# A change to a kernel

A Trainium2 kernel in raw Bass. Each change is traced through the code before it is run; then its result is given, and at the end why.

## The kernel

This version passes the check below. Parts that the changes do not touch are left out, as marked.

~~~python
from contextlib import ExitStack
import concourse.bass as bass
from concourse import mybir
F32 = mybir.dt.float32
BF16 = mybir.dt.bfloat16
I32 = mybir.dt.int32
ALU = mybir.AluOpType
ACT = mybir.ActivationFunctionType
AX = mybir.AxisListType.X
P = 128
EPS = 1e-5
NEG = -1e30
BAD_ROW = 1 << 20
class Chain:
    def __init__(self, eng, sem):
        self.eng, self.sem, self.n = eng, sem, 0
    def after(self, ins):
        ins.then_inc(self.sem, 1)
        self.n += 1
    def sync(self):
        self.eng.wait_ge(self.sem, self.n)
    def link(self, ins):
        self.after(ins)
        self.sync()
    def restart(self):
        self.sync()
        self.eng.sem_clear(self.sem)
        self.n = 0
def build(nc, d, out, sorted0, sorted1, ydram):
    B, S, C = d["L0_attn_x"].shape
    E = d["L0_ffn_router_w"].shape[0]
    F = d["L1_ffn_w1"].shape[2]
    NK = d["L0_attn_Wk"].shape[0]
    LAT = d["L1_attn_wgq"].shape[1]
    H, LH, HD, W, NL = 16, 8, 8, 32, 64
    T = S // P
    NT = B * T
    FC = F // P
    ROW = C + 2
# ... lines 40 to 42 left out
    NB = S // W
# ... lines 44 to 47 left out
    x_v = d["L0_attn_x"].rearrange("b (t p) c -> p (b t) c", p=P)
# ... lines 49 to 51 left out
    with ctx:
        def sb(name, shape, dt=F32):
            return ctx.enter_context(nc.sbuf_tensor(name, shape, dt))
        def sem(name):
# ... lines 56 to 62 stand in the diff
        mix0 = sb("mix0", [P, 2 * E * C])
        mix0_e = mix0[:, :].rearrange("p (e a c) -> p e a c", e=E, a=2)
        weT, eb_bc = mix0_e[:, :, 0, :], mix0_e[:, :, 1, :]
        pre_row = sb("pre_row", [P, ROW])[:, :]
        ident = sb("ident", [P, P])
        onesb = sb("onesb", [P, 512], BF16)
        lower = sb("lower", [P, P], BF16)
# ... lines 70 to 77 left out
        wqT = sb("wqT", [C, C])
        wkT = sb("wkT", [C, NK * C])
        wvT = sb("wvT", [C, NK, C])
        wog = sb("wog", [C, C])
# ... lines 82 to 95 stand in the diff
        wgq = sb("wgq", [C, LAT])
# ... lines 97 to 114 left out
        gate = sb("gate", [P, 2, NT])
# ... lines 116 to 126 left out
        st_all = sb("st_all", [P, NT, 6])
        mean = sb("mean", [P, NT])
        nq = sb("nq", [P, NT])
        st4 = sb("st4", [P, T, 6])
        mv4 = sb("mv4", [P, T, 2])
        rstd = sb("rstd", [P, NT])
        SPACE = 20620
        arena = sb("arena", [P, SPACE + E * F])
        w1 = arena[:, SPACE:SPACE + E * F].rearrange("p (e f) -> p e f", e=E)
        at, limit = [0], [SPACE]
        def start_views(n=0):
            at[0] = n
        def view(n, parts=P, dt=F32):
            a = arena[0:parts, at[0]:at[0] + n]
            at[0] += n
# ... lines 142 to 152 stand in the diff
        s_chain = sem("s_chain")
# ... lines 154 to 167 stand in the diff
        s_rex = sem("s_rex")
# ... lines 169 to 175 stand in the diff
            eng.sem_inc(s_alone, 1)
# ... lines 177 to 195 stand in the diff
                (raw[:, 5, :], d["L0_attn_Wo"]),
                (raw_r[:, 0, :], d["L0_ffn_router_w"]),
                (raw_r[:, 1, :], d["L1_ffn_gate_w"]),
                (raw_e, d["L0_ffn_expert_w"].rearrange("e o c -> o e c")),
                (raw_b, d["L1_ffn_b1"].rearrange("e (j f) -> (e j) f", f=P)),
# ... lines 201 to 217 stand in the diff
                (wq1[:, :], d["L1_attn_wq"]),
# ... lines 219 to 222 left out
                (wgv[:, :], d["L1_attn_wgv"]),
# ... lines 224 to 231 stand in the diff
            prefill(sorted1, s_pre[1])
        def setup_pool(g):
            ch = Chain(g, s_pool)
# ... lines 235 to 240 stand in the diff
            ch.after(g.memset(row_m[:, :], 1.0))
# ... lines 242 to 278 left out
            g.engine_nop().then_inc(s_const, 1)
        def setup_pe(pe):
# ... lines 281 to 321 stand in the diff
            v.wait_ge(s_const, 3)
            ch.link(v.tensor_reduce(head_m[:, :], block1[:, :].rearrange("p (g h) -> p h g", g=G), AX, ALU.add))
# ... lines 324 to 333 left out
            ch.restart()
        def batch(bt):
# ... lines 336 to 364 stand in the diff
                tiles = [i * 2 * T + t for t in range(2 * T)]
                if layer:
# ... lines 367 to 384 stand in the diff
                ch.link(v.tensor_tensor(rs, rs, rs, ALU.mult))
# ... lines 386 to 413 stand in the diff
            else:
                v.tensor_tensor(lg[:, :, :], src, rb_bc[:, :].unsqueeze(1).to_broadcast([P, NT, E]),
                                ALU.add).then_inc(s_lgu, 1)
# ... lines 417 to 470 stand in the diff
            ch = Chain(v, s_chain)
            nt = NT1 if layer else NT0
            v.wait_ge(s_lgu, layer + 1)
# ... lines 474 to 476 left out
            v.engine_nop().then_inc(s_rt, 1)
# ... lines 478 to 493 left out
            v.engine_nop().then_inc(s_rt, 1)
            v.wait_ge(s_rex, layer + 1)
            ch.link(v.tensor_reduce(den[:, :], ex[:, :, :], AX, ALU.add))
            ch.link(v.reciprocal(gate[:, 0, :], den[:, :]))
            if layer:
                ch.link(v.tensor_tensor(rc[:, :, :], ex[:, :, :], m2[:, :, :], ALU.mult))
# ... lines 500 to 507 stand in the diff
            while step < NT:
# ... lines 509 to 515 left out
            v.engine_nop().then_inc(s_rt, 1)
# ... lines 517 to 543 left out
        def routing_act(act, layer):
            act.wait_ge(s_rt, 3 * layer + 1)
            act.activation(ex[:, :, :], ra[:, :, :], ACT.Exp).then_inc(s_rex, 1)
# ... lines 547 to 557 stand in the diff
                                     in_=xr_all[:, t, :], in_offset=None, bounds_check=dst.shape[0] - 1,
                                     oob_is_err=False).then_inc(s_sc, 16)
# ... lines 560 to 565 left out
        a_uk = view(B * 2 * S)
# ... lines 567 to 580 stand in the diff
        a_bd = view(C)
# ... lines 582 to 598 stand in the diff
        (b_kh, b_g, b_gs, b_gt, b_gts, b_st, b_bd, b_out, b_ve, b_sq, b_rl, b_on, b_oTp, b_oTs, b_wo, b_w, b_xu) = (
            sem(n) for n in ("b_kh b_g b_gs b_gt b_gts b_st b_bd b_out b_ve b_sq b_rl b_on b_oTp b_oTs b_wo "
# ... lines 601 to 605 left out
        g_wl = [sem(f"g_wl{r}") for r in range(2)]
# ... lines 607 to 630 stand in the diff
                sp.wait_ge(g_idr, g - 1)
            sp.dma_start(g_x[g % 2], sorted0.rearrange("(n p) c -> p n c", p=P)[:, 4 * g:4 * g + 4, :]).then_inc(
                g_ld[g % 2], 16)
            if g >= 2:
                sp.wait_ge(g_yr, g)
            for j in range(4):
                e = sp.value_load(expert[0:1, 0, 4 * g + j:4 * g + j + 1], min_val=0, max_val=E - 1)
                sp.dma_start(g_w[g % 2][:, j, :, :].rearrange("p a c -> p (a c)"),
                             mix0_e[:, bass.ds(e, 1), :, :].rearrange("p o a c -> p (o a c)")).then_inc(
                    g_wl[g % 2], 16)
        def before(grp):
# ... lines 642 to 693 left out
                    bounds_check=ydram.shape[0] - 1, oob_is_err=False).then_inc(g_sc[r], 16)
# ... lines 695 to 709 stand in the diff
                pe.wait_ge(a_sqr, b + 1)
# ... lines 711 to 765 left out
        def state_pe(pe, three, two, one, grp):
# ... lines 767 to 785 left out
            if two:
# ... lines 787 to 795 stand in the diff
                group_pe_transposes(pe, grp)
# ... lines 797 to 805 stand in the diff
                pe.wait_ge(b_kh, b + 1)
                for k in range(NK):
# ... lines 808 to 898 left out
        def state_pool(g, three, two, one, grp):
            if three:
# ... lines 901 to 903 left out
                xb = x_all[:, bass.ds(b * T, T), :]
                g.tensor_tensor(xb, xb, a_w.rearrange("p (t c) -> p t c", t=T), ALU.add).then_inc(b_xu, 1)
            if before(grp):
                group_pool(g, before(grp))
# ... lines 908 to 924 stand in the diff
        f_y = [view(C) for _ in range(RING)]
# ... lines 926 to 1052 left out
        def y0_loads(sp):
            for r in range(2):
                sp.wait_ge(g_sc[r], 64 * (NGR // 2))
# ... lines 1056 to 1059 left out
        start_views()
# ... lines 1061 to 1067 stand in the diff
        c_gk = view(LH * NL).rearrange("p (h n) -> p h n", h=LH)
# ... lines 1069 to 1080 left out
        c_xp = view(2 * NL).rearrange("p (b n) -> p b n", b=2)
# ... lines 1082 to 1084 left out
        order = [n // 4 * 4 + (0, 2, 1, 3)[n % 4] for n in range(HB)]
# ... lines 1086 to 1111 left out
        c_prdy = [sem(f"c_prdy{n}") for n in range(2)]
# ... lines 1113 to 1119 stand in the diff
        def acc(name, bt):
            k = ACC.index(name) % 4
            return psum[:, k, :], c_rdy[k], c_free[k], acc_uses[name, bt[0]] + bt[1] * (2 * len(ACC) // 4)
# ... lines 1123 to 1126 left out
            return psum[:, 6 + u % 2, :], c_ordy[u % 2], c_ofree[u % 2], batch(bt) * 6 + (u // 2 + 1)
# ... lines 1128 to 1135 stand in the diff
# ... lines 1136 to 1146 left out
# ... lines 1147 to 1160 stand in the diff
            def begin(bank):
                o, rdy, free, n = bank
                pe.wait_ge(free, n)
                return o, rdy
# ... lines 1165 to 1181 stand in the diff
# ... lines 1182 to 1186 left out
                else:
                    w = dict(Q=wq1[:, :], K=wk1[:, :], gl=wgate[:, 0, :, :].rearrange("p h e -> p (h e)"),
                             gr=wgate[:, 1, :, :].rearrange("p h e -> p (h e)"))[name]
                    mm = pe.matmul(o, w, xT, start=True, stop=True)
                mm.then_inc(rdy, 1)
            def scores(u):
                o, rdy = begin(acc(f"S{u}", cur))
# ... lines 1194 to 1378 left out
        def attn1_dve(v, prev, cur, nxt):
            ch = Chain(v, s_chain)
            def bank(x):
                o, rdy, free, n = x
# ... lines 1383 to 1391 stand in the diff
                o, free = bank(pt_bank("GK", cur))
                v.tensor_tensor(c_gk[0:LAT, :, :], o[0:LAT, 0:NL].unsqueeze(1).to_broadcast([LAT, LH, NL]),
                                gk_m[:, 0:LH].unsqueeze(2).to_broadcast([LAT, LH, NL]), ALU.mult).then_inc(free, 1)
                v.wait_ge(free, pt_bank("GK", cur)[3] + 1)
                v.sem_inc(c_gkr, 1)
            def joined():
                o, free = bank(acc("remo", prev))
                v.scalar_tensor_tensor(out=c_cb, in0=c_tr, scalar=1.0, in1=o, op0=ALU.add,
                                       op1=ALU.mult).then_inc(free, 1)
                v.wait_ge(free, acc("remo", prev)[3] + 1)
                v.tensor_tensor(c_cb, c_cb, c_lg, ALU.add).then_inc(c_cbr, 1)
            def onto_stream():
                o, free = bank(acc("out", prev))
                xb = x_all[:, bass.ds(batch(prev) * T, T), :]
# ... lines 1406 to 1465 left out
            ch.restart()
# ... lines 1467 to 1473 stand in the diff
            stage(eng, (B - 1, 0), None, None)
        s_ids = sem("s_ids")
        def ids1(g):
            g.wait_ge(s_sc, 16 * NT * 2)
# ... lines 1478 to 1484 left out
# ... lines 1485 to 1491 stand in the diff
# ... lines 1492 to 1495 left out
            for b in range(B):
# ... lines 1497 to 1499 left out
                sp.dma_start(out_v[:, b * T:(b + 1) * T, :], x_all[:, b * T:(b + 1) * T, :]).then_inc(s_out, 16)
            sp.wait_ge(s_out, 16 * B)
        def last_act(act):
            with act.Fori(0, B // Z) as i:
                for r in range(Z):
                    b = i * Z + r
                    act.wait_ge(z_ld[r], (i + 1) * 32)
                    for t in range(T):
                        ins = act.activation(z_y[r][:, 0, t, :], z_y[r][:, 0, t, :], ACT.Copy,
                                             scale=gate[:, 0, bass.ds(b * T + t, 1)])
                    ins.then_inc(z_s, 1)
        def last_dve(v):
            ch = Chain(v, s_chain)
            with v.Fori(0, B // Z) as i:
                for r in range(Z):
                    b = i * Z + r
                    v.wait_ge(z_ld[r], (i + 1) * 32)
                    for t in range(T):
                        n = b * T + t
                        xt = x_all[:, bass.ds(n, 1), :].rearrange("p a c -> p (a c)")
# ... lines 1520 to 1525 left out
                    xb = x_all[:, bass.ds(b * T, T), :]
                    v.tensor_tensor(xb, xb, z_y[r][:, 0, :, :], ALU.add).then_inc(z_x, 1)
                    ch.restart()
# ... lines 1529 to 1546 stand in the diff
            last_sp(sp)
# ... lines 1548 to 1554 stand in the diff
# ... lines 1555 to 1558 left out
# ... lines 1559 to 1632 stand in the diff
# ... lines 1633 to 1636 left out
def kernel(**inputs):
# ... lines 1638 to 1647 left out
    rows = shape[0] * shape[1]
    experts = inputs["L0_ffn_router_w"].shape[0]
    out = nc.dram_tensor("out_0_dram", shape, F32, kind="ExternalOutput").ap()
    sorted0 = nc.dram_tensor("sorted0", (rows + experts * P, shape[2] + 2), F32, kind="Internal").ap()
# ... lines 1652 to 1656 left out
~~~

## The check

Each version is built for the chip and then run in the instruction-level simulator with its race detector on. The run must end, and the outputs must be finite and agree with the reference within bounds. A version can fail by a data race, a semaphore race, a deadlock, NaN or inf, wrong values, a read of memory that it has not written, or a refusal by the build. The simulator fills memory that was never written with NaN and refuses most reads of bytes that still belong to an earlier tile.

## Change 1, to the kernel above

~~~diff
--- before.py
+++ after.py
@@ -56,7 +56,7 @@
             return ctx.enter_context(nc.semaphore(name))
         x_all = sb("x_all", [P, NT, C])
         xr_all = sb("xr_all", [P, NT, ROW])
-        xnT_all = sb("xnT_all", [C, NT * P])
+        xnT_all = sb("xnT_all", [C, B * (W + S)])
         w2 = sb("w2", [P, E * FC, C])
         b1T = sb("b1T", [P, E * FC])
         b2_bc = sb("b2_bc", [P, E, C])
@@ -82,14 +82,13 @@
         woT = sb("woT", [C, C])
         rwT = sb("rwT", [C, 2, E])
         ones_row = sb("ones_row", [1, P])[:, :]
-        bo_bc = sb("bo_bc", [P, C])
         bv_bc = sb("bv_bc", [P, NK, C])
         rb_bc = sb("rb_bc", [P, E])
         lng = sb("lng", [C, 1])
         lnb = sb("lnb", [C, 1])
         bo_row = sb("bo_row", [1, C])
-        bparts = sb("bparts", [1, 3, 3 * C], BF16)
-        b3 = sb("b3", [P, 3 * C], BF16)
+        bparts = sb("bparts", [3, 3, 4 * C], BF16)
+        b3 = sb("b3", [P, 4 * C], BF16)
         wq1 = sb("wq1", [C, C])
         wk1 = sb("wk1", [C, C])
         wv1 = sb("wv1", [C, C])
@@ -142,11 +141,10 @@
             assert at[0] <= limit[0], at[0]
             return a if dt == F32 else a.bitcast(dt)
         psum = ctx.enter_context(nc.psum_tensor("psum", [P, 8, 512], F32))
-        s_x = sem("s_x")
+        s_x = [sem(f"s_x{b}") for b in range(B)]
         s_w = sem("s_w")
         s_w2 = sem("s_w2")
         s_w3 = sem("s_w3")
-        s_b3 = sem("s_b3")
         s_const = sem("s_const")
         s_pool = sem("s_pool")
         s_pre = [sem(f"s_pre{n}") for n in range(2)]
@@ -154,14 +152,15 @@
         s_achain = sem("s_achain")
         s_tr = sem("s_tr")
         s_trc = sem("s_trc")
-        s_split = sem("s_split")
+        s_bp = sem("s_bp")
+        s_setv = sem("s_setv")
+        s_seta = sem("s_seta")
         s_phase = sem("s_phase")
         s_xn = sem("s_xn")
         s_tp = sem("s_tp")
         s_xT = sem("s_xT")
         s_lgu = sem("s_lgu")
         s_lg = sem("s_lg")
-        s_cp = sem("s_cp")
         s_stat = sem("s_stat")
         s_root = sem("s_root")
         s_rt = sem("s_rt")
@@ -169,7 +168,6 @@
         s_rps = sem("s_rps")
         s_slot = sem("s_slot")
         s_sc = sem("s_sc")
-        s_bo = sem("s_bo")
         s_out = sem("s_out")
         s_alone = sem("s_alone")
         def alone(eng):
@@ -177,19 +175,24 @@
         def phase_end(eng, n):
             eng.drain().then_inc(s_phase, 1)
             eng.wait_ge(s_phase, 3 * n)
+        def xnT(b, lo=0, hi=S):
+            return xnT_all[:, b * (W + S) + W + lo:b * (W + S) + W + hi]
         start_views()
         raw = view(6 * C).rearrange("p (n c) -> p n c", n=6)
         raw_e = view(E * C).rearrange("p (n c) -> p n c", n=E)
         raw_r = view(2 * C, parts=E).rearrange("p (n c) -> p n c", n=2)
         raw_b = view(P, parts=E * FC)
-        brow = view(3 * C, parts=1)
-        bres = view(3 * C, parts=1)
+        brow = view(4 * C, parts=3)
+        bres = view(4 * C, parts=3)
         N_W = 15
         def load_list(eng, sem_, pairs):
             for dst, src in pairs:
                 eng.dma_start(dst, src).then_inc(sem_, 16)
-        def setup_loads(sp):
-            load_list(sp, s_w, [
+        def x_loads(sp):
+            for b in range(B):
+                sp.dma_start(x_all[:, b * T:(b + 1) * T, :], x_v[:, b * T:(b + 1) * T, :]).then_inc(s_x[b], 16)
+        def setup_loads(act):
+            load_list(act, s_w, [
                 (raw[:, 0, :], d["L0_attn_Wq"]),
                 (raw[:, 1:3, :], d["L0_attn_Wk"].rearrange("k o c -> o k c")),
                 (raw[:, 3:5, :], d["L0_attn_Wv"].rearrange("k o c -> o k c")),
@@ -201,17 +204,17 @@
                 (lng[:, :], d["L0_attn_ln_g"].rearrange("(c o) -> c o", o=1)),
                 (lnb[:, :], d["L0_attn_ln_b"].rearrange("(c o) -> c o", o=1)),
                 (bo_row[:, :], d["L0_attn_bo"].rearrange("(o c) -> o c", o=1)),
-                (brow[:, 0:C], d["L0_attn_bq"].rearrange("(o c) -> o c", o=1)),
-                (brow[:, C:3 * C], d["L0_attn_bk"].rearrange("(o k) c -> o (k c)", o=1)),
+                (brow[:, 0:C], d["L0_attn_bq"].partition_broadcast(3)),
+                (brow[:, C:3 * C], d["L0_attn_bk"].rearrange("k c -> (k c)").partition_broadcast(3)),
                 (bv_bc[:, :, :], d["L0_attn_bv"].partition_broadcast(P)),
                 (rb_bc[:, :], d["L0_ffn_router_b"].partition_broadcast(P))])
-            for b in range(B):
-                sp.dma_start(x_all[:, b * T:(b + 1) * T, :], x_v[:, b * T:(b + 1) * T, :]).then_inc(s_x, 16)
         N_W2 = 11
         def late_loads(sp):
             def prefill(dst, sem_):
                 v = dst.rearrange("(n p) c -> p n c", p=P)
                 sp.dma_start(v, pre_row.unsqueeze(1).to_broadcast([P, dst.shape[0] // P, ROW])).then_inc(sem_, 16)
+            sp.wait_ge(s_const, 2)
+            prefill(sorted0, s_pre[0])
             load_list(sp, s_w2, [
                 (glr[:, 0, :], d["L1_attn_gate_local_w"].rearrange("h e -> (h e)").partition_broadcast(P)),
                 (glr[:, 1, :], d["L1_attn_gate_remote_w"].rearrange("h e -> (h e)").partition_broadcast(P)),
@@ -224,8 +227,6 @@
                 (rout[:, :], d["L1_attn_r_out_w"]),
                 (wout[:, :], d["L1_attn_w_out"]),
                 (eb_bc, d["L0_ffn_expert_b"].partition_broadcast(P))])
-            sp.wait_ge(s_const, 2)
-            prefill(sorted0, s_pre[0])
             load_list(sp, s_w3, [
                 (w2[:, :, :], d["L1_ffn_w2"].rearrange("e (j f) h -> f (e j) h", f=P)),
                 (b2_bc[:, :, :], d["L1_ffn_b2"].partition_broadcast(P))])
@@ -235,6 +236,8 @@
             ch.after(g.memset(ident[:, :], 0.0))
             ch.after(g.memset(onesb[:, :], 1.0))
             ch.after(g.memset(b3[:, :], 0.0))
+            ch.after(g.memset(ones_row, 1.0))
+            ch.after(g.memset(xnT_all[:, :].rearrange("p (b n) -> p b n", b=B)[:, :, 0:W], 0.0))
             ch.after(g.memset(pre_row, 0.0))
             ch.after(g.memset(block1[:, :], 1.0))
             ch.after(g.memset(bmask[:, :, :], float(S) ** -2))
@@ -281,41 +284,64 @@
             pe.wait_ge(s_const, 2)
             pe.wait_ge(s_w, 16 * N_W)
             for i in range(4):
-                pe.transpose(psum[:, 0, i * C:(i + 1) * C], raw[:, i, :], ident[:, :])
+                pe.transpose(psum[:, 3, i * C:(i + 1) * C], raw[:, i, :], ident[:, :])
+            pe.transpose(psum[:, 7, 0:C], raw[:, 4, :], ident[:, :])
+            pe.transpose(psum[:, 4, C:2 * C], raw[:, 5, :], ident[:, :])
             for i in range(2):
-                mm = pe.transpose(psum[:, 1, i * C:(i + 1) * C], raw[:, 4 + i, :], ident[:, :])
-            for i in range(2):
-                pe.transpose(psum[:, 1, 2 * C + i * E:2 * C + (i + 1) * E], raw_r[:, i, :], ident[0:E, 0:E])
-            mm = pe.transpose(psum[:, 1, 3 * C:3 * C + E * FC], raw_b, ident[0:E * FC, 0:E * FC])
+                pe.transpose(psum[:, 4, 2 * C + i * E:2 * C + (i + 1) * E], raw_r[:, i, :], ident[0:E, 0:E])
+            mm = pe.transpose(psum[:, 4, 3 * C:3 * C + E * FC], raw_b, ident[0:E * FC, 0:E * FC])
             mm.then_inc(s_tr, 1)
             for e in range(E):
-                mm = pe.transpose(psum[:, 2 + e // 4, (e % 4) * C:(e % 4 + 1) * C], raw_e[:, e, :], ident[:, :])
+                mm = pe.transpose(psum[:, 5 + e // 4, (e % 4) * C:(e % 4 + 1) * C], raw_e[:, e, :], ident[:, :])
             mm.then_inc(s_tr, 1)
-            pe.wait_ge(s_trc, 1)
-            pe.matmul(psum[:, 4, 0:C], lnb[:, 0:1].to_broadcast([C, P]), woT[:, :], start=True, stop=False)
-            pe.wait_ge(s_split, 1)
-            pe.matmul(psum[:, 4, 0:C], ones_row, bo_row[:, :], start=False, stop=True).then_inc(s_tr, 1)
+        def setup_pe_bias(pe):
+            pe.wait_ge(s_seta, 2)
+            pe.wait_ge(s_setv, 4)
+            pe.matmul(psum[:, 7, 0:C], lnb[:, 0:1].to_broadcast([C, P]), woT[:, :], start=True, stop=False)
+            pe.matmul(psum[:, 7, 0:C], ones_row, bo_row[:, :], start=False, stop=True).then_inc(s_tr, 1)
+        def setup_act(act):
+            act.wait_ge(s_w, 16 * N_W)
+            act.wait_ge(s_tr, 1)
+            act.activation(rwT[:, :, :].rearrange("p a e -> p (a e)"), psum[:, 4, 2 * C:2 * C + 2 * E],
+                           ACT.Copy).then_inc(s_seta, 1)
+            act.activation(woT[:, :], psum[:, 4, C:2 * C], ACT.Copy).then_inc(s_seta, 1)
+            act.activation(wog[:, :], psum[:, 4, C:2 * C], ACT.Copy, scale=lng[:, 0:1]).then_inc(s_seta, 1)
+            act.activation(b1T[:, :], psum[:, 4, 3 * C:3 * C + E * FC], ACT.Copy).then_inc(s_seta, 1)
+            act.wait_ge(s_tr, 2)
+            act.activation(weT, psum[:, 5:7, :].rearrange("p a (b c) -> p (a b) c", c=C), ACT.Copy).then_inc(s_seta, 1)
+        N_SETA = 5
         def setup_dve(v):
-            ch = Chain(v, s_chain)
-            v.memset(ones_row, 1.0).then_inc(s_split, 1)
-            v.wait_ge(s_w, 16 * N_W)
             v.wait_ge(s_tr, 1)
-            ch.after(v.tensor_tensor(wqT[:, :], psum[:, 0, 0:C], ident[:, :], ALU.add))
-            ch.after(v.tensor_tensor(wkT[:, :].rearrange("p (k c) -> p k c", k=NK),
-                                     psum[:, 0, C:3 * C].rearrange("p (k c) -> p k c", k=NK),
-                                     ident[:, :].unsqueeze(1).to_broadcast([P, NK, C]), ALU.add))
-            ch.after(v.tensor_tensor(wvT[:, 0, :], psum[:, 0, 3 * C:4 * C], ident[:, :], ALU.add))
-            ch.after(v.tensor_tensor(wvT[:, 1, :], psum[:, 1, 0:C], ident[:, :], ALU.add))
-            ch.after(v.tensor_copy(rwT[:, :, :].rearrange("p a e -> p (a e)"), psum[:, 1, 2 * C:2 * C + 2 * E]))
-            ch.after(v.tensor_scalar(wog[:, :], psum[:, 1, C:2 * C], lng[:, 0:1], None, ALU.mult))
-            ch.after(v.tensor_copy(b1T[:, :], psum[:, 1, 3 * C:3 * C + E * FC]))
-            v.tensor_copy(woT[:, :], psum[:, 1, C:2 * C]).then_inc(s_trc, 1)
-            ch.sync()
-            v.wait_ge(s_tr, 2)
-            ch.after(v.tensor_copy(weT, psum[:, 2:4, :].rearrange("p a (b c) -> p (a b) c", c=C)))
+            v.tensor_tensor(wqT[:, :], psum[:, 3, 0:C], ident[:, :], ALU.add).then_inc(s_setv, 1)
+            v.tensor_tensor(wkT[:, :].rearrange("p (k c) -> p k c", k=NK),
+                            psum[:, 3, C:3 * C].rearrange("p (k c) -> p k c", k=NK),
+                            ident[:, :].unsqueeze(1).to_broadcast([P, NK, C]), ALU.add).then_inc(s_setv, 1)
+            v.tensor_tensor(wvT[:, 0, :], psum[:, 3, 3 * C:4 * C], ident[:, :], ALU.add).then_inc(s_setv, 1)
+            v.tensor_tensor(wvT[:, 1, :], psum[:, 7, 0:C], ident[:, :], ALU.add).then_inc(s_setv, 1)
+        def setup_dve_bias(v):
             v.wait_ge(s_tr, 3)
-            v.tensor_copy(bo_bc[:, :], psum[:, 4, 0:C]).then_inc(s_bo, 1)
-            ch.restart()
+            v.tensor_copy(brow[:, 3 * C:4 * C], psum[0:3, 7, 0:C]).then_inc(s_setv, 1)
+        N_SETV = 5
+        def biases_pool(g):
+            g.wait_ge(s_w, 16 * N_W)
+            g.wait_ge(s_setv, N_SETV)
+            g.tensor_copy(bparts[:, 0, :], brow).then_inc(s_bp, 1)
+            g.wait_ge(s_bp, 1)
+            g.tensor_tensor(bres, brow, bparts[:, 0, :], ALU.subtract).then_inc(s_bp, 1)
+            g.wait_ge(s_bp, 2)
+            g.tensor_copy(bparts[:, 1, :], bres).then_inc(s_bp, 1)
+            g.wait_ge(s_bp, 3)
+            g.tensor_tensor(bres, bres, bparts[:, 1, :], ALU.subtract).then_inc(s_bp, 1)
+            g.wait_ge(s_bp, 4)
+            g.tensor_copy(bparts[:, 2, :], bres).then_inc(s_bp, 1)
+            g.wait_ge(s_bp, 5)
+            for k in range(3):
+                g.tensor_scalar(bparts[:, k, :], bparts[:, k, :], ident[0:3, k:k + 1], None, ALU.mult).then_inc(s_bp, 1)
+            g.wait_ge(s_bp, 8)
+            g.tensor_tensor(bparts[:, 0, :], bparts[:, 0, :], bparts[:, 1, :], ALU.add).then_inc(s_bp, 1)
+            g.wait_ge(s_bp, 9)
+            g.tensor_tensor(b3[0:3, :], bparts[:, 0, :], bparts[:, 2, :], ALU.add).then_inc(s_bp, 1)
+        N_BP = 10
         def layer1_dve(v):
             ch = Chain(v, s_chain)
             v.wait_ge(s_w2, 16 * N_W2)
@@ -336,29 +362,19 @@
             return bt[0] + bt[1] * 2
         def two_deep(eng, stage):
             stage(eng, None, (0, 0))
-            with eng.Fori(0, B // 2 - 1) as i:
+            for i in range(B // 2 - 1):
                 stage(eng, (0, i), (1, i))
                 stage(eng, (1, i), (2, i))
             stage(eng, (B - 2, 0), (B - 1, 0))
             stage(eng, (B - 1, 0), None)
-        def biases_dve(v):
-            ch = Chain(v, s_chain)
-            ch.link(v.tensor_copy(bparts[:, 0, :], brow[:, :]))
-            ch.link(v.tensor_tensor(bres[:, :], brow[:, :], bparts[:, 0, :], ALU.subtract))
-            ch.link(v.tensor_copy(bparts[:, 1, :], bres[:, :]))
-            ch.link(v.tensor_tensor(bres[:, :], bres[:, :], bparts[:, 1, :], ALU.subtract))
-            v.tensor_copy(bparts[:, 2, :], bres[:, :]).then_inc(s_split, 1)
-            v.wait_ge(s_split, 2)
-            ch.restart()
         start_views(8200)
-        xns = [view(T * C).rearrange("p (t c) -> p t c", t=T) for _ in range(2)]
-        xns_T = [view(T * P) for _ in range(2)]
         yl = [view(T * C).rearrange("p (t c) -> p t c", t=T) for _ in range(2)]
         s_yl = [sem(f"s_yl{r}") for r in range(2)]
         s_yu = sem("s_yu")
-        s_xT2 = sem("s_xT2")
         s_rn = sem("s_rn")
         NP2 = B // 2
+        def flat(a, n):
+            return a[:, n:n + 1, :].rearrange("p a c -> p (a c)")
         def norm_dve(v, layer):
             def statistics(i):
                 ch = Chain(v, s_chain)
@@ -367,18 +383,19 @@
                     for t, n in enumerate(tiles):
                         if t % T == 0:
                             v.wait_ge(s_yl[t // T], 16 * (i + 1))
-                        xt = x_all[:, bass.ds(n, 1), :].rearrange("p a c -> p (a c)")
+                        xt = flat(x_all, n)
                         ch.after(v.scalar_tensor_tensor(out=xt, in0=yl[t // T][:, t % T, :],
-                                                        scalar=gate[:, 0, bass.ds(n, 1)], in1=xt,
+                                                        scalar=gate[:, 0, n:n + 1], in1=xt,
                                                         op0=ALU.mult, op1=ALU.add))
                     ch.sync()
                     v.sem_inc(s_yu, 2)
-                for n in tiles:
-                    xt = x_all[:, bass.ds(n, 1), :].rearrange("p a c -> p (a c)")
-                    ch.after(v.bn_stats(st_all[:, bass.ds(n, 1), :].rearrange("p a c -> p (a c)"), xt))
+                for t, n in enumerate(tiles):
+                    if not layer and t % T == 0:
+                        v.wait_ge(s_x[n // T], 16)
+                    ch.after(v.bn_stats(flat(st_all, n), flat(x_all, n)))
                 ch.sync()
-                me, qe, mo, qo = (st_all[:, bass.ds(i * 2 * T, 2 * T), k] for k in (1, 2, 4, 5))
-                m, rs, q = (a[:, bass.ds(i * 2 * T, 2 * T)] for a in (mean, rstd, nq))
+                me, qe, mo, qo = (st_all[:, i * 2 * T:(i + 1) * 2 * T, k] for k in (1, 2, 4, 5))
+                m, rs, q = (a[:, i * 2 * T:(i + 1) * 2 * T] for a in (mean, rstd, nq))
                 ch.after(v.tensor_tensor(m, me, mo, ALU.add))
                 ch.after(v.tensor_tensor(rs, me, mo, ALU.subtract))
                 ch.link(v.tensor_tensor(q, qe, qo, ALU.add))
@@ -386,28 +403,30 @@
                 ch.link(v.scalar_tensor_tensor(out=rs, in0=rs, scalar=C / 4.0, in1=q, op0=ALU.mult, op1=ALU.add))
                 v.tensor_scalar(rs, rs, 1.0 / C, EPS, ALU.mult, ALU.add).then_inc(s_stat, 1)
                 ch.restart()
-            def copies(i):
-                for r in range(2):
-                    b = i * 2 + r
-                    v.wait_ge(s_xn, B * layer + b + 1)
-                    v.tensor_copy(xr_all[:, bass.ds(b * T, T), 0:C], xns[r]).then_inc(s_cp, 1)
-            def scales(i):
+            def rows(i):
                 ch = Chain(v, s_chain)
-                m, rs = (a[:, bass.ds(i * 2 * T, 2 * T)] for a in (mean, rstd))
+                m, rs = (a[:, i * 2 * T:(i + 1) * 2 * T] for a in (mean, rstd))
                 v.wait_ge(s_root, NP2 * layer + i + 1)
                 alone(v)
                 ch.link(v.reciprocal(rs, rs))
-                v.scalar_tensor_tensor(out=m, in0=m, scalar=-0.5, in1=rs, op0=ALU.mult,
-                                       op1=ALU.mult).then_inc(s_rn, 1)
+                ch.link(v.scalar_tensor_tensor(out=m, in0=m, scalar=-0.5, in1=rs, op0=ALU.mult, op1=ALU.mult))
+                for b in (2 * i, 2 * i + 1):
+                    for t in range(T):
+                        n = b * T + t
+                        ins = v.tensor_scalar(xr_all[:, n, 0:C], flat(x_all, n), rstd[:, n:n + 1], mean[:, n:n + 1],
+                                              ALU.mult, ALU.add)
+                    ins.then_inc(s_xn, 1)
                 ch.restart()
             statistics(0)
-            scales(0)
-            with v.Fori(1, NP2) as i:
+            for i in range(1, NP2):
                 statistics(i)
-                copies(i - 1)
-                scales(i)
-            copies(NP2 - 1)
-            v.wait_ge(s_lg, B * (layer + 1) + 2)
+                rows(i - 1)
+                if i == 2 and not layer:
+                    setup_dve(v)
+            rows(NP2 - 1)
+            if not layer:
+                setup_dve_bias(v)
+            v.wait_ge(s_lg, B * (layer + 1))
             src = psum[:, 2, 0:NT * E].rearrange("p (t e) -> p t e", t=NT)
             if layer:
                 v.tensor_copy(lg[:, :, :], src).then_inc(s_lgu, 1)
@@ -417,54 +436,39 @@
         def norm_pe(pe, layer):
             def stage(pe, prev, cur):
                 if cur:
-                    r = cur[0] % 2
-                    k = batch(cur) + B * layer
+                    b = batch(cur)
+                    k = b + B * layer
                     pe.wait_ge(s_xn, k + 1)
-                    pe.wait_ge(s_xT2, k + 1)
+                    if k >= 2:
+                        pe.wait_ge(s_xT, k - 1)
                     for t in range(T):
-                        mm = pe.transpose(psum[:, r, t * P:(t + 1) * P], xns[r][:, t, :], ident[:, :])
+                        mm = pe.transpose(psum[:, b % 2, t * P:(t + 1) * P], xr_all[:, b * T + t, 0:C], ident[:, :])
                     mm.then_inc(s_tp, 1)
                 if prev:
-                    r = prev[0] % 2
                     b = batch(prev)
                     pe.wait_ge(s_xT, b + (B * layer + 1))
                     for t in range(T):
-                        mm = pe.matmul(psum[:, 2, bass.ds(b * (T * E) + t * E, E)],
-                                       xns_T[r][:, t * P:(t + 1) * P], rwT[:, layer, :], start=True, stop=True)
+                        mm = pe.matmul(psum[:, 2, b * (T * E) + t * E:b * (T * E) + (t + 1) * E],
+                                       xnT(b, t * P, (t + 1) * P), rwT[:, layer, :], start=True, stop=True)
                     mm.then_inc(s_lg, 1)
             two_deep(pe, stage)
         def norm_act(act, layer):
-            def roots(i):
-                rs = rstd[:, bass.ds(i * 2 * T, 2 * T)]
+            def root(i):
+                rs = rstd[:, i * 2 * T:(i + 1) * 2 * T]
                 act.wait_ge(s_stat, i + (NP2 * layer + 1))
                 act.activation(rs, rs, ACT.Sqrt).then_inc(s_root, 1)
-            def rows(i):
-                act.wait_ge(s_rn, i + (NP2 * layer + 1))
-                for r in range(2):
-                    b = i * 2 + r
-                    k = b + B * layer
-                    act.wait_ge(s_tp, k + 1)
-                    act.wait_ge(s_cp, k + 1)
-                    for t in range(T):
-                        n = bass.ds(b * T + t, 1)
-                        ins = act.activation(xns[r][:, t, :], x_all[:, n, :].rearrange("p a c -> p (a c)"),
-                                             ACT.Identity, bias=mean[:, n], scale=rstd[:, n])
-                    ins.then_inc(s_xn, 1)
             def channels(i):
-                for r in range(2):
-                    b = i * 2 + r
-                    k = b + B * layer
-                    act.wait_ge(s_tp, k + 3)
-                    act.wait_ge(s_lg, k + 1)
-                    act.activation(xns_T[r], psum[:, r, :], ACT.Copy).then_inc(s_xT, 1)
-                    act.activation(xnT_all[:, bass.ds(b * S, S)], psum[:, r, :], ACT.Copy).then_inc(s_xT2, 1)
-            roots(0)
-            with act.Fori(0, NP2 - 1) as i:
-                rows(i)
-                roots(i + 1)
+                for b in (2 * i, 2 * i + 1):
+                    act.wait_ge(s_tp, B * layer + b + 1)
+                    act.activation(xnT(b), psum[:, b % 2, :], ACT.Copy).then_inc(s_xT, 1)
+            root(0)
+            root(1)
+            if not layer:
+                setup_act(act)
+            for i in range(NP2):
+                if i + 2 < NP2:
+                    root(i + 2)
                 channels(i)
-            rows(NP2 - 1)
-            channels(NP2 - 1)
         def bc_e(a):
             return a.unsqueeze(2).to_broadcast([P, NT, E])
         def routing_dve(v, layer):
@@ -500,8 +504,8 @@
                 ch.link(v.tensor_reduce(tie[:, :], rc[:, :, :], AX, ALU.add))
                 ch.link(v.tensor_tensor(gate[:, 1, :], tie[:, :], gate[:, 0, :], ALU.mult))
             v.wait_ge(s_rps, layer + 1)
-            tot = psum[:, 5, 0:NT * E].rearrange("p (t e) -> p t e", t=NT)
-            before = psum[:, 4, 0:NT * E].rearrange("p (t e) -> p t e", t=NT)
+            tot = psum[:, 7, 0:NT * E].rearrange("p (t e) -> p t e", t=NT)
+            before = psum[:, 6, 0:NT * E].rearrange("p (t e) -> p t e", t=NT)
             ch.link(v.tensor_copy(ra[:, :, :], tot))
             src, dst = ra, rc
             step = 1
@@ -547,11 +551,11 @@
         def routing_pe(pe, layer):
             pe.wait_ge(s_rt, 3 * layer + 2)
             m = mb[:, :, :].rearrange("p t e -> p (t e)")
-            pe.matmul(psum[:, 4, 0:NT * E], lower[:, :], m, start=True, stop=True)
-            pe.matmul(psum[:, 5, 0:NT * E], onesb[:, 0:P], m, start=True, stop=True).then_inc(s_rps, 1)
+            pe.matmul(psum[:, 6, 0:NT * E], lower[:, :], m, start=True, stop=True)
+            pe.matmul(psum[:, 7, 0:NT * E], onesb[:, 0:P], m, start=True, stop=True).then_inc(s_rps, 1)
         def scatter_pool(g, layer, choice, dst):
             g.wait_ge(s_slot, layer + 1)
-            g.wait_ge(s_cp, B * (layer + 1) + 2)
+            g.wait_ge(s_xn, B * (layer + 1))
             g.wait_ge(s_pre[layer], 16)
             for t in range(NT):
                 g.indirect_dma_start(out=dst, out_offset=bass.IndirectOffsetOnAxis(ap=slot[:, choice, t:t + 1], axis=0),
@@ -567,14 +571,13 @@
         a_zqs = view(B * S)
         a_nn = view(B * NN)
         both = at[0]
-        a_xT = [view(S) for _ in range(2)]
         a_uq = [view(S) for _ in range(2)]
         a_tk = [view(2 * S) for _ in range(2)]
         a_sq = [view(S) for _ in range(2)]
         a_k2 = view(2 * S)
+        assert at[0] - both <= 6600
         start_views(both)
         a_kh = [view(2 * S).rearrange("p (t k c) -> p t k c", t=T, k=NK) for _ in range(2)]
-        a_zq = [view(S) for _ in range(2)]
         a_G = view(2 * NG).rearrange("p (k c) -> p k c", k=NK)
         a_GT = view(2 * C).rearrange("p (k c) -> p k c", k=NK)
         a_s = view(2 * C).rearrange("p (k c) -> p k c", k=NK)
@@ -582,17 +585,17 @@
         a_on = view(S).rearrange("p (t c) -> p t c", t=T)
         a_oT = view(S)
         a_w = view(S)
-        g_x = [view(4 * ROW).rearrange("p (j c) -> p j c", j=4) for _ in range(2)]
         g_y = view(4 * C).rearrange("p (j c) -> p j c", j=4)
         g_xT = view(4 * P)
+        a_o = [view(S).rearrange("p (t c) -> p t c", t=T) for _ in range(2)]
+        assert at[0] - both <= 6600
+        start_views(both + 6600)
+        g_x = [view(4 * ROW).rearrange("p (j c) -> p j c", j=4) for _ in range(2)]
         g_w = [view(8 * C).rearrange("p (j a c) -> p j a c", j=4, a=2) for _ in range(2)]
-        a_o = [view(S).rearrange("p (t c) -> p t c", t=T) for _ in range(2)]
         limit[0] = SPACE
         small = [cmp_[:, k:k + n] for k, n in ((0, NKN), (NKN, NQN), (NKN + NQN, NQN), (NKN + 2 * NQN, T),
                                                (NKN + 2 * NQN + T, T), (NKN + 2 * NQN + 2 * T, T))]
         a_kn, a_rq, a_ve, a_rl, a_nb = small[0], small[1:3], small[3], small[4], small[5]
-        a_ld = [sem(f"a_ld{r}") for r in range(2)]
-        b_ld = [sem(f"b_ld{r}") for r in range(2)]
         (a_q, a_tqr, a_uqr, a_zqr, a_sqr, a_nsq, a_nsu, a_k, a_tkr, a_ukr, a_k2r, a_red, a_root, b_all) = (
             sem(n) for n in ("a_q a_tqr a_uqr a_zqr a_sqr a_nsq a_nsu a_k a_tkr a_ukr a_k2r a_red a_root "
                              "b_all").split())
@@ -607,24 +610,10 @@
         g_sc = [sem(f"g_sc{r}") for r in range(2)]
         NGR = NT0 // 4
         assert NGR == B + 2
-        def attn0_loads(sp):
-            sp.wait_ge(s_phase, 6)
-            for b in range(B):
-                if b >= 2:
-                    sp.wait_ge(a_k, b - 1)
-                sp.dma_start(a_xT[b % 2], xnT_all[:, b * S:(b + 1) * S]).then_inc(a_ld[b % 2], 16)
-            sp.wait_ge(b_all, 1)
-            for b in range(B):
-                if b >= 2:
-                    sp.wait_ge(b_out, b - 1)
-                sp.dma_start(a_zq[b % 2], a_zqs[:, b * S:(b + 1) * S]).then_inc(b_ld[b % 2], 16)
-                if b == 0:
-                    sp.wait_ge(s_sc, 16 * NT)
-                    group_load(sp, 0)
-                    group_load(sp, 1)
-                else:
-                    group_load(sp, b + 1)
-            group_load(sp, B + 1)
+        def group_loads(sp):
+            sp.wait_ge(s_sc, 16 * NT)
+            for grp in range(NGR):
+                group_load(sp, grp)
         def group_load(sp, g):
             if g >= 2:
                 sp.wait_ge(g_xTp, g - 1)
@@ -695,15 +684,14 @@
         def feat_pe(pe, prev, cur):
             if cur:
                 b, r = batch(cur), cur[0] % 2
-                pe.wait_ge(a_ld[r], (cur[1] + (cur[0] // 2 + 1)) * 16)
                 pe.wait_ge(a_uqr, b + 1)
                 pe.matmul(psum[:, r, :], b3[:, 0:C], onesb[:, :], start=True, stop=False)
-                pe.matmul(psum[:, r, :], wqT[:, :], a_xT[r], start=False, stop=True).then_inc(a_q, 1)
+                pe.matmul(psum[:, r, :], wqT[:, :], xnT(b), start=False, stop=True).then_inc(a_q, 1)
                 pe.wait_ge(a_ukr, b + 1)
                 for t in range(T):
                     o = psum[:, 2 + 2 * r + t // 2, (t % 2) * 2 * C:(t % 2 + 1) * 2 * C]
                     pe.matmul(o, onesb[:, 0:P], b3[:, C:3 * C], start=True, stop=False)
-                    mm = pe.matmul(o, a_xT[r][:, t * P:(t + 1) * P], wkT[:, :], start=False, stop=True)
+                    mm = pe.matmul(o, xnT(b, t * P, (t + 1) * P), wkT[:, :], start=False, stop=True)
                 mm.then_inc(a_k, 1)
             if prev:
                 b, r = batch(prev), prev[0] % 2
@@ -787,9 +775,8 @@
                 b, r = batch(two), two[0] % 2
                 pe.wait_ge(b_bd, b + 1)
                 alone(pe)
-                pe.wait_ge(b_ld[r], (two[1] + (two[0] // 2 + 1)) * 16)
                 for t in range(T):
-                    mm = pe.matmul(psum[:, 4, t * C:(t + 1) * C], a_zq[r][:, t * P:(t + 1) * P],
+                    mm = pe.matmul(psum[:, 4, t * C:(t + 1) * C], a_zqs[:, b * S + t * P:b * S + (t + 1) * P],
                                    a_bd, start=True, stop=True)
                 mm.then_inc(b_out, 1)
             if three:
@@ -797,9 +784,11 @@
                 b = batch(three)
                 pe.wait_ge(b_oTs, b + 1)
                 pe.wait_ge(b_w, b + 1)
+                pe.matmul(psum[:, 7, :], onesb[:, 0:P], b3[:, 3 * C:4 * C].unsqueeze(1).to_broadcast([P, T, C]),
+                          start=True, stop=False, skip_group_check=True)
                 for t in range(T):
                     mm = pe.matmul(psum[:, 7, t * C:(t + 1) * C], a_oT[:, t * P:(t + 1) * P], wog[:, :],
-                                   start=True, stop=True)
+                                   start=False, stop=(t == T - 1), skip_group_check=True)
                 mm.then_inc(b_wo, 1)
             if one:
                 b, r = batch(one), one[0] % 2
@@ -908,17 +897,11 @@
         def states(eng, stage):
             stage(eng, None, None, (0, 0), (0, 0))
             stage(eng, None, (0, 0), (1, 0), (1, 0))
-            with eng.Fori(0, B // 2 - 1) as i:
+            for i in range(B // 2 - 1):
                 stage(eng, (0, i), (1, i), (2, i), (2, i))
                 stage(eng, (1, i), (2, i), (3, i), (3, i))
             stage(eng, (B - 2, 0), (B - 1, 0), None, (B, 0))
             stage(eng, (B - 1, 0), None, None, (B + 1, 0))
-        def bias_pool(g):
-            g.wait_ge(s_bo, 1)
-            g.wait_ge(s_phase, 6)
-            with g.Fori(0, B) as b:
-                xb = x_all[:, bass.ds(b * T, T), :]
-                g.tensor_tensor(xb, xb, bo_bc[:, :].unsqueeze(1).to_broadcast([P, T, C]), ALU.add).then_inc(s_bo, 1)
         start_views()
         RING = 8
         f_x = [view(ROW) for _ in range(RING)]
@@ -1061,7 +1044,6 @@
         W2 = 2 * W
         XP = W + S
         NP_ = NB // 2
-        c_xT = [view(XP) for _ in range(2)]
         c_kz = view(G * XP).rearrange("p (g n) -> p g n", g=G)
         c_q = mix0[:, 0:NB * P].rearrange("p (n h q) -> p n h q", n=NB, h=G)
         c_gq = view(S)
@@ -1113,7 +1095,6 @@
         c_pfree = [sem(f"c_pfree{n}") for n in range(2)]
         c_ordy = [sem(f"c_ordy{n}") for n in range(2)]
         c_ofree = [sem(f"c_ofree{n}") for n in range(2)]
-        c_ld = [sem(f"c_ld{n}") for n in range(2)]
         (c_init, c_xpr, c_qr, c_gqr, c_gkr, c_tr_, c_sxr, c_pr, c_pTr, c_zr, c_remr, c_rTr, c_cbr) = (
             sem(n) for n in ("c_init c_xpr c_qr c_gqr c_gkr c_tanh c_sxr c_pr c_pTr c_zr c_remr c_rTr "
                              "c_cbr").split())
@@ -1128,8 +1109,8 @@
         def attn1_init(g):
             ch = Chain(g, s_pool)
             g.sem_clear(s_pool)
-            g.wait_ge(s_phase, 12)
-            for a in (c_xT[0], c_xT[1], c_kz[:, 0, :], c_kz[:, 1, :], c_kz[:, 2, :], c_kz[:, 3, :]):
+            g.wait_ge(s_phase, 6)
+            for a in (c_kz[:, 0, :], c_kz[:, 1, :], c_kz[:, 2, :], c_kz[:, 3, :]):
                 ch.link(g.memset(a[:, 0:W], 0.0))
             step = S // NL
             ch.link(g.memset(c_gq[LAT:P, :], 1.0))
@@ -1147,14 +1128,6 @@
             ch.link(g.memset(c_gv[0:64, :, 0, HD:HD + 1], 1.0))
             ch.link(g.memset(c_gv[64:P, :, 1, HD:HD + 1], 1.0))
             g.engine_nop().then_inc(c_init, 1)
-        def attn1_loads(sp):
-            sp.wait_ge(c_init, 1)
-            for b in range(B):
-                if b >= 2:
-                    _, rdy, _, n = acc("gr", (b - 2, 0))
-                    sp.wait_ge(rdy, n)
-                    sp.wait_ge(c_xpr, b - 1)
-                sp.dma_start(c_xT[b % 2][:, W:XP], xnT_all[:, b * S:(b + 1) * S]).then_inc(c_ld[b % 2], 16)
         def unit_at(s, lag, prev, cur):
             return (s - lag, cur) if s >= lag else (U + s - lag, prev)
         def attn1_pe(pe, prev, cur, nxt):
@@ -1165,17 +1138,15 @@
             def project(name, bt):
                 if not bt:
                     return
-                r = bt[0] % 2
-                xT = c_xT[r][:, W:XP]
-                if name == "Q":
-                    pe.wait_ge(c_ld[r], (bt[1] + (bt[0] // 2 + 1)) * 16)
+                b = batch(bt)
+                xT = xnT(b)
                 if name in ("GV", "GK"):
                     pe.wait_ge(c_xpr, batch(bt) + 1)
                 o, rdy = begin(pt_bank(name, bt) if name == "GK" else acc(name, bt))
                 if name[0] == "V":
                     for j in range(NP_ // 2):
                         first = W * (int(name[1]) * HB + order[2 * j])
-                        mm = pe.matmul(o[:, j * C:(j + 1) * C], c_xT[r][:, first:first + 2 * W2], wv1[:, :],
+                        mm = pe.matmul(o[:, j * C:(j + 1) * C], xnT(b, first - W, first - W + 2 * W2), wv1[:, :],
                                        start=True, stop=True)
                 elif name == "GV":
                     mm = pe.matmul(o[:, 0:LAT], c_xp.rearrange("p b n -> p (b n)"), wgv[:, :], start=True,
@@ -1383,9 +1354,7 @@
                 v.wait_ge(rdy, n)
                 return o, free
             def pooled():
-                r = cur[0] % 2
-                v.wait_ge(c_ld[r], (cur[1] + (cur[0] // 2 + 1)) * 16)
-                ch.link(v.tensor_reduce(c_xp[:, 0, :], c_xT[r][:, W:XP].rearrange("p (n e) -> p n e", n=NL), AX,
+                ch.link(v.tensor_reduce(c_xp[:, 0, :], xnT(batch(cur)).rearrange("p (n e) -> p n e", n=NL), AX,
                                         ALU.add))
                 v.tensor_copy(c_xp[:, 1, :], c_xp[:, 0, :]).then_inc(c_xpr, 1)
             def latent_keys():
@@ -1467,7 +1436,7 @@
         def attn1(eng, stage):
             stage(eng, None, None, (0, 0))
             stage(eng, None, (0, 0), (1, 0))
-            with eng.Fori(0, B // 2 - 1) as i:
+            for i in range(B // 2 - 1):
                 stage(eng, (0, i), (1, i), (2, i))
                 stage(eng, (1, i), (2, i), (3, i))
             stage(eng, (B - 2, 0), (B - 1, 0), None)
@@ -1485,7 +1454,7 @@
         z_s = sem("z_s")
         z_x = sem("z_x")
         def last_sp(sp):
-            sp.wait_ge(s_phase, 15)
+            sp.wait_ge(s_phase, 9)
             for r in range(RING):
                 sp.wait_ge(f_sc[r], 16 * ((NT1U - r - 1) // RING + 1))
             def load(b):
@@ -1529,18 +1498,14 @@
         block = ctx.enter_context(nc.Block())
         @block.sync
         def _(sp):
-            setup_loads(sp)
+            x_loads(sp)
             late_loads(sp)
-            sp.wait_ge(s_split, 2)
-            for k in range(3):
-                sp.dma_start(b3[k:k + 1, :], bparts[:, k, :]).then_inc(s_b3, 16)
-            attn0_loads(sp)
-            sp.wait_ge(s_phase, 9)
+            group_loads(sp)
+            sp.wait_ge(s_phase, 3)
             sp.wait_ge(b_xu, 1 + B)
             y0_loads(sp)
             sp.dma_start(w1, d["L1_ffn_w1"].rearrange("e h f -> h e f")).then_inc(s_w3, 16)
-            attn1_loads(sp)
-            sp.wait_ge(s_phase, 15)
+            sp.wait_ge(s_phase, 9)
             sp.wait_ge(s_sc, 16 * NT * 3)
             sp.wait_ge(s_w3, 48)
             ffn_sp(sp)
@@ -1548,7 +1513,7 @@
         @block.gpsimd
         def _(g):
             setup_pool(g)
-            bias_pool(g)
+            biases_pool(g)
             scatter_pool(g, 0, 0, sorted0)
             states(g, state_pool)
             group_pool(g, (B + 1, 0))
@@ -1559,74 +1524,69 @@
             ffn_pool(g)
         @block.scalar
         def _(act):
-            phase_end(act, 1)
+            setup_loads(act)
             norm_act(act, 0)
-            phase_end(act, 2)
             routing_act(act, 0)
             two_deep(act, feat_act)
             roots_act(act)
             states(act, state_act)
-            phase_end(act, 3)
+            phase_end(act, 1)
             norm_act(act, 1)
-            phase_end(act, 4)
+            phase_end(act, 2)
             routing_act(act, 1)
             act.wait_ge(c_init, 1)
             attn1(act, attn1_act)
-            phase_end(act, 5)
+            phase_end(act, 3)
             ffn_act(act)
             last_act(act)
         @block.vector
         def _(v):
-            for s, n in [(s_tp, 2), (s_lg, 2), (s_xT2, 2), (s_cp, 2), (a_uqr, 2), (a_zqr, 2), (a_ukr, 2),
+            for s, n in [(a_uqr, 2), (a_zqr, 2), (a_ukr, 2),
                          (a_nsu, 2), (a_nsq, 1), (a_red, 1), (b_w, 1), (b_xu, 1), (g_yr, 1)] + [
                     (q, 1) for q in c_free + c_pfree + c_ofree]:
                 v.sem_inc(s, n)
-            setup_dve(v)
-            phase_end(v, 1)
-            v.wait_ge(s_x, 16 * B)
             norm_dve(v, 0)
-            phase_end(v, 2)
-            biases_dve(v)
             routing_dve(v, 0)
+            two_deep(v, feat_dve)
             layer1_dve(v)
-            v.wait_ge(s_bo, 1 + B)
-            two_deep(v, feat_dve)
             roots_dve(v)
             states(v, state_dve)
             group_results(v, (B + 1, 0))
-            phase_end(v, 3)
+            phase_end(v, 1)
             v.wait_ge(s_sc, 16 * NT)
             v.wait_ge(b_xu, 1 + B)
             norm_dve(v, 1)
-            phase_end(v, 4)
+            phase_end(v, 2)
             routing_dve(v, 1)
             v.wait_ge(c_init, 1)
             attn1(v, attn1_dve)
-            phase_end(v, 5)
+            phase_end(v, 3)
             v.wait_ge(s_w3, 48)
             ffn_dve(v)
             last_dve(v)
         @block.tensor
         def _(pe):
             setup_pe(pe)
-            phase_end(pe, 1)
+            pe.wait_ge(s_seta, 1)
             norm_pe(pe, 0)
-            phase_end(pe, 2)
+            setup_pe_bias(pe)
             pe.wait_ge(s_const, 3)
+            pe.wait_ge(s_seta, N_SETA)
+            pe.wait_ge(s_setv, N_SETV)
             routing_pe(pe, 0)
-            pe.wait_ge(s_b3, 48)
-            pe.wait_ge(s_rt, 3)
+            pe.wait_ge(s_bp, N_BP)
+            pe.wait_ge(s_lgu, 1)
             two_deep(pe, feat_pe)
             pe.wait_ge(s_w2, 16 * N_W2)
             states(pe, state_pe)
             group_pe_products(pe, (B + 1, 0))
-            phase_end(pe, 3)
+            phase_end(pe, 1)
             norm_pe(pe, 1)
-            phase_end(pe, 4)
+            phase_end(pe, 2)
             routing_pe(pe, 1)
             pe.wait_ge(c_init, 1)
             attn1(pe, attn1_pe)
-            phase_end(pe, 5)
+            phase_end(pe, 3)
             pe.wait_ge(s_w3, 48)
             ffn_pe(pe)
 _INS = ["L0_attn_x", "L0_attn_Wq", "L0_attn_bq", "L0_attn_Wk", "L0_attn_bk", "L0_attn_Wv", "L0_attn_bv",
~~~

### Trace

1. Diff, hunk by hunk.
- `xnT_all` becomes B segments of W+S columns; `bo_bc` goes; `bparts` and `b3` become 4*C wide.
- Semaphores: `s_x` per batch; `s_bp`, `s_setv`, `s_seta` new; `s_b3`, `s_split`, `s_cp`, `s_bo` gone.
- Setup loads move to the ACT queue, x loads to SP; `prefill(sorted0)` now precedes the `s_w2` list.
- Pool memsets `ones_row` and the pads. Setup transposes use banks 3 to 7; evacuation is split over ACT and DVE; `biases_pool` is new.
- Fori loops in `two_deep`, `states` and `attn1` become Python loops. DVE writes the norm rows into `xr_all`; ACT evacuates to `xnT`.
- Routing moves to banks 6 and 7. `a_xT`, `a_zq`, `c_xT` and their loads go; `group_loads` replaces `attn0_loads`.
- Bias enters bank 7 through a matmul. Phases fall from 5 to 3; `layer1_dve` moves behind `feat_dve`.

2. Setup order. PE increments `s_tr` to 1 after banks 3, 7, 4, and to 2 after banks 5 and 6. ACT makes 5 `s_seta` increments, DVE 4 plus 1 `s_setv`. `setup_pe_bias` waits `s_seta` 2 (woT done) and `s_setv` 4 (bank 7 evacuated) before writing bank 7, and makes `s_tr` 3. `setup_dve_bias` waits for 3. `routing_pe` waits 5 and 5 before banks 6 and 7. Closed.

3. Does the norm pipeline deadlock? B is not printed; `start_views(8200)` beside `a_uk = view(B * 2 * S)` suggests 8 with S=512, so NP2=4. DVE runs statistics 0, 1, rows 0, statistics 2, rows 1, `setup_dve` (i == 2), statistics 3, rows 2, rows 3. ACT runs root 0, root 1, `setup_act`, root 2, channels 0, root 3, channels 1, channels 2, channels 3. PE needs `s_seta` 1, which follows `s_tr` 1; neither depends on `norm_pe`. Root 2 needs `s_stat` 3, reached before rows 1. PE for k=2 waits `s_xT` 1, the evacuation of batch 0 out of bank 0; for k=7 it waits 6. Layer 1 starts at k=8 and `s_xT` is then 8. No cycle. If B were 4, `i == 2` would never occur; the printed view size speaks against that.

4. `s_xn`: the increment is on the fourth row instruction of each batch; earlier ones are in the strict FIFO. PE waits k+1, scatter waits B*(layer+1). In layer 1 DVE rewrites `xr_all` only after `v.wait_ge(s_sc, 16 * NT)`. Closed.

5. Bias split. `brow` has three equal rows; columns 3C:4C come from `psum[0:3, 7, 0:C]` (VectorE may read PSUM). Pool touches SBUF only, which its lack of a PSUM port demands. Every step waits on `s_bp`: 1, 2, 3, 4, 5, 8, 9, ending at 10. Multiplying part k by `ident[0:3, k:k+1]` leaves it in row k, so the sum of the rows of `b3` restores the bias. PE waits `N_BP`. The arena bytes of `brow` lie under `a_uk`, whose writes follow `feat_pe`, hence `s_bp` 10. Closed.

6. Output bias: a start=True matmul of `onesb` by broadcast `b3[:, 3*C:4*C]` fills all 512 columns of bank 7, then four start=False matmuls add to 128 columns each. Per the Trainium skill's PSUM page the bits set by the first make the others accumulate. It replaces the bias formerly added to `x_all`. Values agree.

7. Pads: `xnT(b, first - W, first - W + 2 * W2)` starts at -32 for first=0, inside the pad memset by Pool. With NB=16 and HB=8, the largest first is 32*13=416, giving 384 to 512. Inside.

8. Bank 6 and 7 reads by `routing_dve` against `feat_pe`: PE now waits only `s_lgu` 1 instead of `s_rt` 3. The printed cur part uses banks 0 to 5. The prev part waits `a_sqr`; its banks and producer are left out, so this remains open.

9. Views. First group: 1024+2048+1024+1024=5120, under 6600. Second: 2048+2*NG+256+256+128+512+512+512+512+512+1024=6272+2*NG; NG is not shown. `g_x` and `g_w` sit behind both, so early loads do not touch feature or state buffers. Total SBUF growth is about 1.5 KiB for B=8; the full sum cannot be formed.

10. Phase counts: `attn1_init` waits 6, two phases of three engines; `last_sp` waits 9; SP waits 3 before `y0_loads`. These match.

11. Among the removed waits in `attn0_loads`: `sp.wait_ge(s_phase, 6)` and, before the first group load, `sp.wait_ge(b_all, 1)`. What did they order? `group_load` copies `mix0_e[:, bass.ds(e, 1), :, :]`, both a=0 (`weT`) and a=1 (`eb_bc`), into `g_w`, and reads `expert`.
`weT`: ACT writes it with the fifth `s_seta`; PE waits 5 before `routing_pe`; `s_rps` gates DVE, then `s_slot`, scatter, `s_sc`. Ordered.
`expert`: written inside left-out DVE lines; its place against `s_slot` is unseen.

12. `eb_bc`: written by `(eb_bc, d["L0_ffn_expert_b"].partition_broadcast(P))`, an SP DMA counted on `s_w2`. The old DVE stream ran `layer1_dve`, with `v.wait_ge(s_w2, 16 * N_W2)`, before `feat_dve`; by its name and place `b_all` follows the features and roots, so SP inherited that wait. Now `layer1_dve` follows `feat_dve`, and SP has only `sp.wait_ge(s_sc, 16 * NT)` before group 0.
Does `s_sc` imply `s_w2`? `scatter_pool` waits `s_slot` 1, `s_xn` 8 and `s_pre[0]` 16. The prefill is issued ahead of the `s_w2` list, so its completion says nothing of that list. The `s_slot` chain goes through `s_lgu`, `s_rps`, `s_seta`, `s_setv`, `s_const`, `s_w`; no printed link waits `s_w2`. PE's `s_w2` wait comes after `feat_pe`. For grp 0 and 1 `group_load` has no other wait.

13. Does the common SP queue order the two DMAs? The DMA page of the Trainium skill says a DMA that reads what an earlier one wrote needs its completion semaphore; the same queue or engine does not order them. So the read of `eb_bc` for `g_w[0]` is unordered against its write, although in time the load likely lands far earlier. A wait in the left-out Pool or DVE lines could still close it.

14. Weighing: no deadlock or value fault was found. The missing `s_w2` order before the first `g_w` copy exists on every schedule, and a detector that goes by ordering should report it even when the data arrived. The open points of steps 8 and 11 would also be data races. The forecast is a data race on `mix0`, tempered by unseen lines and by how the detector treats DMAs of one queue.

Verdict before the run: it fails with a data race (chance of passing: 42 in 100).

### Result

The version failed with a data race.

~~~text
RaceCondition: Single-core race (core 0)
READ(mix0) without proper synchronization with prior op WRITE(mix0) that updates s_w2 to 176, but this READ only waited on s_w2 >= 0. Both are SDMA packets (numbered per (queue, engine) ring, over the whole run, in the order their producers registered them): prior is packets on HWDGE queue of SP (qSPDynamicHW) engines 0,1,2,3,4,5,6,7,8,9,10,11,12,13,14,15 (#19 on engine 0); current is packets on HWDGE queue of SP (qSPDynamicHW) engines 0,1,2,3,4,5,6,7,8,9,10,11,12,13,14,15 (#24 on engine 0): same ring (engine 0), but no packet from #19 up to (not including) #24 carries DMB, and a bit on the la [cut]
Prior Instruction I-72 :  SP DMACopy out=[dt.float32@mix0_set+128:[[2048, 128], [256, 8], [1, 128]]] in=[dt.float32@in_L0_ffn_expert_b_dram_set:[[0, 128], [128, 8], [1, 128]]] queue=qSPDynamicHW mode=Copy oob_is_err=True cce_op=AluOpType.bypass single_packet=False ant_dge_precooked=True  update:S[s_w2]+=16
Current Instruction I-93 :  SP DMACopy out=[dt.float32@arena_set+21464:[[24716, 128], [1, 256]]] in=[dt.float32@mix0_set:R[SP_tmp_91][[2048, 128], [1, 256]]] queue=qSPDynamicHW mode=Copy oob_is_err=True cce_op=AluOpType.bypass single_packet=False ant_dge_precooked=False  update:S[g_wl0]+=16
~~~

## Trying a fix

Steps 12 to 14 found this: I-72 is the `eb_bc` load, the last of `N_W2` = 11 on `s_w2` (176 = 16 * 11); I-93 is a `g_w[0]` copy, waited count 0. The message is cut. SP must wait for all 176 before its first group; later groups inherit that.

~~~diff
--- before.py
+++ after.py
@@ -612,4 +612,5 @@
         assert NGR == B + 2
         def group_loads(sp):
+            sp.wait_ge(s_w2, 16 * N_W2)
             sp.wait_ge(s_sc, 16 * NT)
             for grp in range(NGR):
~~~

SP issues all eleven loads in `late_loads` before this wait, so once SP stands at this wait the count 176 is reached without help from another engine and no deadlock arises. It is the full count, so no later increment can disturb it, and it takes no space. The run had already passed the first read of `expert`. A hidden race remains possible in the states, where PSUM banks and waits are partly left out, or in layer 1. Chance of passing: 74 in 100.

The patched version passed the check.

The pass confirms the missing `s_w2` wait and clears the pair; the patched version was not run on a chip. The patch cures the fault. Placed at the top of `group_loads`, the wait also holds back the first `g_x` load and `value_load`, which read nothing of that list. Directly before the first `g_w` copy in `group_load` it would order the same pair and leave those two free of it. The pass does not prove each hunk alone.

## Why change 1 failed

The deciding rule is on the DMA page of the Trainium skill: a DMA that reads what another wrote needs that DMA's completion semaphore, and a shared ring does not order such a read after the write. Before the change, SP's `b_all` wait likely carried the order, through DVE's `layer1_dve` ahead of `feat_dve`; the producer of `b_all` is left out. A chip has the same unordered read and could take stale biases; much work lies between, and no chip run shows it.

The trace in hindsight. Steps 12 and 13 decided it, naming the write, the read and the missing wait.

Step 12 says "SP has only `sp.wait_ge(s_sc, 16 * NT)` before group 0"; SP also executes `sp.wait_ge(s_const, 2)` in `late_loads`, though ahead of the list and so of no help.

The result settles step 13's doubt: no left-out wait closed the pair. The message argues from waits and barriers and does not say whether the bytes had arrived.

Step 11's "Ordered" for `weT` rests on the unseen `s_slot` increment; the patched version adds no wait for `weT` and passes, which agrees with that step. Steps 8 and 11 left banks of `feat_pe`'s second part and `expert` open; the patched version leaves those lines alone and passes. Steps 7 and 9 also rest on shapes not printed. Step 1 has the x loads move to SP; they were on SP already, inside `setup_loads(sp)`.

To carry over. When a change drops a wait before a DMA, or moves the engine step that carried a load's completion wait, list each buffer the later DMA reads and find what orders each write before it, such as a wait of the issuing engine on the writer's semaphore, or on another engine that has itself waited for it. An earlier place on the same DMA queue does not count.
